# A change to a kernel

A Trainium2 kernel in raw Bass. Each change is traced through the code before it is run; then its result is given, and at the end why.

## The inputs

From the reference program:

~~~python
kernel_name = 'mk_adj_preln_d4_adj_r2_7baa1c'
~~~

The reference program's inputs, by name, type and shape:

~~~text
x: float32 [128, 64, 384]
adj: float32 [128, 64, 64]
L0_gnn_W_left: float32 [2, 384, 384]
L0_gnn_W_right: float32 [2, 384, 384]
L0_gnn_W_lin: float32 [2, 384, 384]
L0_gnn_b_lin: float32 [2, 384]
L0_gnn_ln_a: float32 [2, 384]
L0_gnn_ln_b: float32 [2, 384]
L1_gnn_Wq: float32 [384, 384]
L1_gnn_bq: float32 [384]
L1_gnn_Wk: float32 [384, 384]
L1_gnn_bk: float32 [384]
L1_gnn_Wv: float32 [384, 384]
L1_gnn_bv: float32 [384]
L1_gnn_beta: float32 []
L2_gnn_Wl: float32 [2, 384, 384]
L2_gnn_bl: float32 [2, 384]
L2_gnn_Ws: float32 [2, 384, 384]
L2_gnn_bs: float32 [2, 384]
L2_gnn_Wr: float32 [2, 384, 384]
L2_gnn_br: float32 [2, 384]
L2_gnn_ln_w: float32 [2, 384]
L2_gnn_ln_b: float32 [2, 384]
L3_gnn_Wq: float32 [384, 384]
L3_gnn_Wk: float32 [384, 384]
L3_gnn_Wv: float32 [384, 384]
L3_gnn_bv: float32 [384]
L3_gnn_Wo: float32 [384, 384]
L3_gnn_bo: float32 [384]
~~~

## The kernel

This version passes the check below. Parts that the changes do not touch are left out, as marked.

~~~python
from contextlib import ExitStack
import numpy as np
import concourse.bass as bass
from concourse import mybir
F32 = mybir.dt.float32
F32R = mybir.dt.float32r
ALU = mybir.AluOpType
ACT = mybir.ActivationFunctionType
AX = mybir.AxisListType
P = 128
S = 64
H = 384
C = H // P
B = 128
T = 4
# ... lines 16 to 32 left out
PHASES = [
    dict(kind="gnn", mats=(0, 1, 2), wT=2, wN=1, rows=(V_L0B0,), cols=(), norm=None, first=True, second=False),
    dict(kind="gnn", mats=(3, 4, 5), wT=2, wN=1, rows=(V_L0B1, V_L0A1, V_L0N1), cols=(V_L0A0, V_L0N0), norm=True,
         first=False, second=True),
    dict(kind="att1", mats=(7, 6, 8), wT=2, wN=1, rows=(V_BV,), cols=(V_BK, V_BQ), norm=None, first=False,
         second=False),
    dict(kind="gcn", mats=(9, 10, 11), wT=0, wN=3, rows=(V_BL0, V_BS0, V_BR0), cols=(), norm=None, first=True,
         second=False),
    dict(kind="gcn", mats=(12, 13, 14), wT=0, wN=3, rows=(V_BL1, V_BS1, V_BR1, V_G1, V_N1), cols=(V_G0, V_N0),
         norm=True, first=False, second=True),
    dict(kind="att3", mats=(16, 15, 17, 18), wT=2, wN=1, rows=(V_BV3, V_BO3), cols=(), norm=None, first=False,
         second=False),
]
COLS = [r for ph in PHASES for r in ph["cols"]]
class Group:
    def __init__(self, turn, p):
        self.turn, self.p = turn, p
    def __add__(self, d):
        return Group(self.turn, self.p + d)
    @property
    def par(self):
        return self.p % 2
    @property
    def index(self):
        return self.turn * 2 + self.p
    @property
    def slot(self):
        return ((self.turn + self.p // 2) % 2) * 2 + self.p % 2
class Steps:
    def __init__(self, sem):
        self.sem, self.per, self.base = sem, 4, LEAD
    def at(self, g, k):
        return g.turn * (2 * self.per) + (g.p * self.per + k + 1 + self.base)
    def next_phase(self):
        self.base += NG * self.per
class Loads:
    def __init__(self, sems):
        self.sems, self.base, self.used = sems, 1, True
    def sem(self, g):
        return self.sems[g.par]
    def at(self, g):
        return g.turn * 16 + 16 * (g.p // 2 + 1 + self.base)
    def next_phase(self):
        self.base += NG // 2 if self.used else 0
def graph_layers(nc, x_in, adj, w_all, v_all, v_cols, beta, masks, x_mid, z_mid, out):
    x_view = [t.rearrange("(g t p) f -> g p t f", p=P, t=T) for t in (x_in, x_mid, z_mid, out)]
# ... lines 79 to 81 left out
    with ExitStack() as ctx:
        def sb(name, shape, dt=F32):
            return ctx.enter_context(nc.sbuf_tensor(name, shape, dt))
        def sem(name):
            return ctx.enter_context(nc.semaphore(name))
# ... lines 87 to 90 left out
        rows = sb("rows", [P, 5, H])
        cols_all = sb("cols_all", [P, len(COLS), C])
        beta_sb = sb("beta_sb", [P, 1])
        halfs = sb("halfs", [P, 2, T])
        x_ring = sb("x_ring", [P, 4, T, H])
# ... lines 96 to 116 left out
        at = [0]
        def take(*shape):
            n = int(np.prod(shape))
            view = room[:, at[0]:at[0] + n]
            at[0] += n
            assert at[0] <= ROOM, at[0]
# ... lines 123 to 141 left out
        at[0] = 0
# ... lines 143 to 145 left out
        at[0] = 2 * C * GT
# ... lines 147 to 160 left out
        names = ("bn ag ve rstd nb z relu hi lo pp evac_t kxd kxa evac_n s stt mxr absr sub ex sm ri n0 n1 tp pt av o "
                 "olo y xr xb bm bm2 aup alt t1 t2 t3 um nm dd dg dT dT2 cx cc bs ba rp rr vv sq dn rc nbb z1 m1 m2 m3").split()
        st = {n: Steps(sem(f"{n}_done")) for n in names}
        ld = {n: Loads([sem(f"{n}_even"), sem(f"{n}_odd")]) for n in "x_in z_in adj_in adj_in2 stored".split()}
        settled = sem("settled")
        boot, mask_in, par_in = sem("boot"), sem("mask_in"), sem("par_in")
        col_in, w_in, w_split = sem("col_in"), sem("w_in"), sem("w_split")
        keys_clear, px_clear = sem("keys_clear"), sem("px_clear")
        init_done = sem("init_done")
        A = {n: s.at for n, s in st.items()}
        def done(ins, name):
            return ins.then_inc(st[name].sem, 1)
        def after(eng, name, g, k):
            eng.wait_ge(st[name].sem, A[name](g, k))
        def settle(eng):
            eng.sem_inc(settled, 1)
        def tile_at(g, u, one):
            if u < T:
                return [(g, u)]
            return [(g + 1, u - T)] if one else []
        def n_parts(ph):
            return ph["wT"] * C + ph["wN"] * T
        def set_per(ph):
            kind = ph["kind"]
            used = "relu hi lo pp evac_n s ex tp " + {
                "gnn": "evac_t aup alt t1 t2 t3 dd dT cx bs ba rp sq dn rc nbb z1 ",
                "gcn": "um nm dd dg dT dT2 cx cc bs ba rp rr vv sq nbb z1 ",
                "att1": "evac_t kxd kxa stt mxr sub sm ri n0 n1 pt av o y xr bm bm2 ",
                "att3": "evac_t kxd kxa stt mxr sub sm ri n0 n1 pt av o y xr absr rc olo xb ",
            }[kind]
            used += "" if ph["norm"] else "bn ag ve rstd nb z "
            used += "m1 m2 m3 xr " if ph["second"] else ""
# ... lines 193 to 196 left out
            ld["z_in"].used = bool(ph["norm"])
            ld["adj_in2"].used = not kind.startswith("att")
            st["pp"].per = C + n_parts(ph)
            st["evac_n"].per = ph["wN"] * T
            if kind == "gnn":
                st["evac_t"].per = ph["wT"] * C
# ... lines 203 to 206 left out
        def end_phase():
            for s in (*st.values(), *ld.values()):
                s.next_phase()
        def reset():
            for s in st.values():
                s.base = LEAD
            for s in ld.values():
                s.base = 1
        def phases():
            reset()
            for n, ph in enumerate(PHASES):
                set_per(ph)
                yield n, ph
                end_phase()
        def enter(eng, n):
            if n and not PHASES[n]["second"]:
# ... lines 223 to 229 stand in the diff
                    body(Group(turn, p), True, True)
            body(Group(LOOP, 0), True, False)
            body(Group(LOOP, 1), False, False)
        def evac_of_part(eng, ph, g, j):
            kind = ph["kind"]
            nT = ph["wT"] * C
            if j >= nT:
                after(eng, "evac_n", g, j - nT)
            elif kind == "gnn":
                after(eng, "evac_t", g, j)
            elif j >= C:
                after(eng, "evac_t", g, j - C)
            elif j < C - 1:
                after(eng, "kxd", g, j)
            else:
                after(eng, "kxa", g, 0)
        def par_total(n):
            return 16 * sum(len(p["rows"]) for p in PHASES[:n + 1])
        def w_total(n):
            return sum(len(p["mats"]) for p in PHASES[:n + 1])
        block = ctx.enter_context(nc.Block())
        @block.sync
        def _(sp):
            sp.wait_ge(boot, 1)
# ... lines 254 to 261 stand in the diff
                from_z = ph["norm"] is not None
                enter(sp, n)
                def load_x(src, g, index):
                    sp.wait_ge(ld["stored"].sem(g), ld["stored"].at(g + -4))
                    sp.dma_start(x_ring[:, bass.ds(g.slot, 1)].rearrange("p a t f -> p (a t) f"),
                                 src[bass.ds(index, 1)].rearrange("a p t f -> p (a t) f")).then_inc(
                                     ld["x_in"].sem(g), 16)
                def load_z(g, index):
                    after(sp, "pp", g + -1, C - 1)
                    sp.dma_start(z_sb[:], zs[bass.ds(index, 1)].rearrange("a p t f -> p (a t) f")).then_inc(
                        ld["z_in"].sem(g), 16)
                def load_adj(ph, g, index):
                    if ph["kind"].startswith("att"):
                        sp.dma_start(adjc[:, g.par], adjc_view[bass.ds(index, 1)].rearrange(
                            "a p t k -> p (a t) k")).then_inc(ld["adj_in"].sem(g), 16)
                    else:
                        for a in (0, 1):
                            sp.dma_start(adjx[a * S:(a + 1) * S, g.par, :, a * S:(a + 1) * S],
                                         adj_view[bass.ds(index, 1), a].rearrange("z q t k -> q (z t) k")).then_inc(
                                             (ld["adj_in"] if a == 0 else ld["adj_in2"]).sem(g), 16)
                def load_w(n, m):
                    first = w_total(n - 1) + m
                    if first:
                        sp.wait_ge(w_split, 2 * first)
                    sp.dma_start(w_raw[:], w_view[PHASES[n]["mats"][m]]).then_inc(w_in, 16)
                if n == 0:
                    load_w(n, 0)
# ... lines 289 to 294 stand in the diff
                for i, r in enumerate(ph["rows"]):
                    sp.dma_start(rows[:, i], v_all[r:r + 1, :].to_broadcast([P, H])).then_inc(par_in, 16)
                if n == 0:
                    load_adj(ph, Group(0, 0), 0)
                    load_adj(ph, Group(0, 1), 1)
                if from_z:
                    load_z(Group(0, 1), 1)
                    for g in (0, 1):
                        load_x(xs, Group(0, g), g)
                for g in (2, 3):
                    g_ = Group(0, g)
                    sp.wait_ge(ld["x_in"].sem(g_), ld["x_in"].at(g_ + -2))
                    load_x(xs, g_, g)
                def body(g, one, two):
                    if from_z and two:
                        load_z(g + 2, (g + 2).index)
                    after(sp, result_of(ph), g, T - 1)
                    dst = zs if ph["first"] else xd
                    sp.dma_start(dst[bass.ds(g.index, 1)].rearrange("a p t f -> p (a t) f"),
                                 x_ring[:, bass.ds(g.slot, 1)].rearrange("p a t f -> p (a t) f")).then_inc(
                                     ld["stored"].sem(g), 16)
                    if two:
                        load_adj(ph, g + 2, (g + 2).index)
                with sp.Fori(0, LOOP - 1) as turn:
# ... lines 319 to 322 left out
                nxt = PHASES[n + 1] if n + 1 < len(PHASES) else None
                for k in range(4):
# ... lines 325 to 329 left out
                    if nxt and k == 3:
                        for m in range(1, len(nxt["mats"])):
# ... lines 332 to 338 left out
            for par in (0, 1):
                sp.wait_ge(ld["stored"].sems[par], 16 * ld["stored"].base)
        @block.gpsimd
        def _(pool):
            for s in st.values():
                pool.sem_inc(s.sem, LEAD)
            for s in ld.values():
                for q in s.sems:
                    pool.sem_inc(q, 16)
            nc.gpsimd.memset(halfs[:, 0], 0.5).then_inc(boot, 1)
            nc.gpsimd.memset(halfs[:, 1], -0.5).then_inc(init_done, 1)
            nc.gpsimd.memset(adjx[:], 0.0).then_inc(init_done, 1)
            pool.wait_ge(init_done, 2)
            for n, ph in phases():
                kind = ph["kind"]
                pool.wait_ge(mask_in, 32)
                def norm_root(g):
                    after(pool, "ve", g, 0)
# ... lines 357 to 363 stand in the diff
                    for par in (0, 1):
                        nc.gpsimd.memset(k_x[:, par], 0.0).then_inc(keys_clear, 1)
                    def shift(g, t):
                        b = t % 2
                        after(pool, "mxr", g, t)
                        if kind == "att3":
                            after(pool, "absr", g, t)
                        after(pool, "n1", g, t - 1)
                        done(nc.gpsimd.tensor_tensor(s_sb[:, b], s_sb[:, b],
                                                     mx[:, b].unsqueeze(2).to_broadcast([P, HEADS, S]),
                                                     ALU.subtract), "sub")
                    def norm_low(g, t):
                        b = t % 2
                        after(pool, "ri", g, t)
                        after(pool, "tp", g, C * t - 1)
                        after(pool, "sub", g, t)
# ... lines 380 to 389 stand in the diff
                                norm_root(g + 2)
                                after(pool, "rstd", g + 2, 0)
                    shift(Group(0, 0), 0)
                    norm_low(Group(0, 0), 0)
                    shift(Group(0, 0), 1)
                else:
                    if kind == "gnn":
                        def upper(g):
                            pool.wait_ge(ld["adj_in"].sem(g), ld["adj_in"].at(g))
                            pool.wait_ge(ld["adj_in2"].sem(g), ld["adj_in2"].at(g))
                            after(pool, "t1", g + -2, T - 1)
# ... lines 401 to 403 left out
                    def root_of(g, t):
                        b = t % 2
                        after(pool, "ba" if kind == "gnn" else "vv", g, t)
                        after(pool, "dn" if kind == "gnn" else "z1", g, t - 2)
# ... lines 408 to 413 left out
                    def affine(g, t):
                        b = t % 2
                        if ph["second"]:
                            after(pool, "z1", g, t)
                            done(nc.gpsimd.tensor_tensor(y_sb[:, b], y_sb[:, b], rows[:, ph["wN"]], ALU.mult), "m1")
                            after(pool, "m1", g, t)
                            done(nc.gpsimd.tensor_tensor(y_sb[:, b], y_sb[:, b], rows[:, ph["wN"] + 1], ALU.add),
                                 "m2")
                            after(pool, "m2", g, t)
                            settle(pool)
                            done(nc.gpsimd.tensor_scalar(y_sb[:, b], y_sb[:, b], 0.0, None, ALU.max), "m3")
                            if t == 0:
                                pool.wait_ge(ld["x_in"].sem(g), ld["x_in"].at(g))
                            after(pool, "m3", g, t)
                            settle(pool)
                            x_t = x_ring[:, bass.ds(g.slot, 1), t].rearrange("p a f -> p (a f)")
                            done(nc.gpsimd.tensor_tensor(x_t, y_sb[:, b], x_t, ALU.add), "xr")
                    pool.wait_ge(par_in, par_total(n))
                    def body(g, one, two):
# ... lines 433 to 438 stand in the diff
                            if t == 1 and two and not ph["norm"]:
                                norm_root(g + 2)
                    if kind == "gnn":
                        upper(Group(0, 0))
                    root_of(Group(0, 0), 0)
                sweep(pool, body)
        @block.tensor
        def _(pe):
            pe.wait_ge(boot, 1)
            pe.wait_ge(mask_in, 32)
            ident = mask[:, K_ID]
            for n, ph in phases():
                kind = ph["kind"]
                nT, nP = ph["wT"] * C, n_parts(ph)
                def turn_h(g, first=False):
                    if ph["norm"]:
                        pe.wait_ge(ld["z_in"].sem(g), ld["z_in"].at(g))
                    else:
                        after(pe, "z", g, T - 1)
                    for c in range(C):
                        if c < 2:
                            if not first:
                                evac_of_part(pe, ph, g + -1, nP - 2 + c)
# ... lines 462 to 471 left out
                def project(g, j):
                    if j == 0:
                        after(pe, "lo", g, C - 1)
                    if j < 2:
                        after(pe, "relu", g, j + 1)
                    else:
                        evac_of_part(pe, ph, g, j - 2)
                    dst = pp[bank(g, C + j)]
                    k = 0
                    for c in range(C):
                        for wpart, hpart in ((w_hi, h_hi), (w_hi, h_lo), (w_lo, h_hi)):
                            if j < nT:
                                m, oc = divmod(j, C)
                                mm = nc.tensor.matmul(dst, wpart[:, m, c, oc * P:(oc + 1) * P], hpart[:, c, :],
                                                      start=(k == 0), stop=(k == 3 * C - 1))
                            else:
                                m, t = divmod(j - nT, T)
                                mm = nc.tensor.matmul(dst[:, 0:H], hpart[:, c, t * P:(t + 1) * P],
                                                      wpart[:, ph["wT"] + m, c, :],
                                                      start=(k == 0), stop=(k == 3 * C - 1))
                            k += 1
                    done(mm, "pp")
                if kind.startswith("att"):
# ... lines 495 to 507 left out
                    def turn_p(g, t, *cs):
                        if 0 in cs:
                            after(pe, "n0", g, t)
                            after(pe, "n1", g, t)
# ... lines 512 to 517 left out
                    def mix(g, t):
# ... lines 519 to 521 left out
                        after(pe, "olo" if kind == "att3" else "o", g, t - 1)
# ... lines 523 to 530 left out
                    def finish(g, t):
                        b = t % 2
                        after(pe, "xr", g, t - 1)
# ... lines 534 to 546 left out
                    def body(g, one, two):
                        def part(*js):
                            for j in js:
                                if one:
                                    project(g + 1, j)
                        def ahead(t):
                            for v in tile_at(g, t + 2, one):
                                score(*v)
                        for t in (0, 1, 2):
                            turn_p(g, t, 0, 1)
                            part(3 * t)
                            turn_p(g, t, 2)
                            ahead(t)
                            mix(g, t)
                            part(3 * t + 1, 3 * t + 2)
                            finish(g, t)
# ... lines 563 to 572 stand in the diff
                        b = t % 2
                        sc = scores[:, b * 512:(b + 1) * 512]
                        if kind == "gnn":
                            if t == 0:
                                after(pe, "evac_t", g, nT - 1)
                                pe.wait_ge(ld["adj_in"].sem(g), ld["adj_in"].at(g))
                                pe.wait_ge(ld["adj_in2"].sem(g), ld["adj_in2"].at(g))
                            after(pe, "t2", g, t - 2)
                            nc.tensor.transpose(sc[:, 2 * P:3 * P], adjx[:, g.par, t], ident)
                            for c in range(C):
                                mm = nc.tensor.matmul(sc[:, 0:2 * P], h_full[:, g.par, c, t * P:(t + 1) * P],
                                                      m_T[:, g.par, c, t].rearrange("p a k -> p (a k)"),
# ... lines 585 to 597 left out
                    def mix(g, t):
                        b = t % 2
                        if kind == "gnn":
# ... lines 601 to 603 left out
                            after(pe, "z1", g, t - 2)
# ... lines 605 to 614 left out
                    def body(g, one, two):
                        def part(*js):
                            for j in js:
                                if one:
                                    project(g + 1, j)
                        def ahead(t):
                            for v in tile_at(g, t + 2, one):
                                score(*v)
                        def turn_next(t):
                            for v in tile_at(g, t + 1, one):
                                turn_d(*v)
                        for t in (0, 1):
                            mix(g, t)
                            ahead(t)
                            part(3 * t)
                            turn_next(t)
                            part(3 * t + 1, 3 * t + 2)
                        mix(g, 2)
                        part(6)
                        ahead(2)
                        part(7)
                        turn_next(2)
                        part(8)
                        turn_next(3)
                        part(*range(9, nP))
                        if two:
                            turn_h(g + 2)
                        mix(g, 3)
# ... lines 643 to 651 stand in the diff
                if not kind.startswith("att"):
                    turn_d(Group(0, 0), 0)
                sweep(pe, body)
        @block.scalar
        def _(act):
            act.wait_ge(boot, 1)
            for n, ph in phases():
# ... lines 659 to 665 stand in the diff
                        return
                    if t == 0:
                        after(act, "nb", g, 0)
                        after(act, "pp", g + -1, C - 1)
                    settle(act)
                    done(nc.scalar.activation(z_sb[:, t], x_ring[:, bass.ds(g.slot, 1), t].rearrange(
                        "p a f -> p (a f)"), ACT.Identity, bias=negb[:, t:t + 1], scale=rstd[:, t:t + 1]), "z")
                def activate(g, c):
                    after(act, "pp", g, c)
                    if att:
                        after(act, "lo", g + -1, c)
                        dst = h_tmp[:, c]
# ... lines 678 to 680 left out
                    if ph["norm"]:
                        ins = nc.scalar.activation(dst, src, ACT.Relu, bias=cols[:, 1, c:c + 1],
                                                   scale=cols[:, 0, c:c + 1])
# ... lines 684 to 686 left out
                if att:
                    def keep_q(g, c):
                        after(act, "pp", g, 2 * C + c)
                        src = pp[(g.p * st["pp"].per + 2 * C + c) % 2]
                        if kind == "att1":
                            ins = nc.scalar.activation(q_T[:, g.par, c], src, ACT.Identity, bias=cols[:, 1, c:c + 1])
# ... lines 693 to 695 left out
                    def keep_k(g):
# ... lines 697 to 699 left out
                        for j in range(HC):
# ... lines 701 to 703 left out
                            if kind == "att1":
                                ins = nc.scalar.activation(dst, s3, ACT.Identity, bias=cols[r, 0, c:c + 1])
# ... lines 706 to 732 left out
                    def body(g, one, two):
                        def ahead(t):
                            for v in tile_at(g, t + 1, one):
                                exps(*v)
                        for t in range(T):
                            keep_p(g, t)
                            ahead(t)
# ... lines 740 to 753 left out
                else:
# ... lines 755 to 778 left out
                    def scaled(g, t):
# ... lines 780 to 782 left out
                        if ph["first"]:
                            dst = x_ring[:, bass.ds(g.slot, 1), t].rearrange("p a f -> p (a f)")
                            settle(act)
                        else:
                            after(act, "xr", g, t - 2)
                            dst = y_sb[:, b]
                        done(nc.scalar.activation(dst, src, ACT.Identity, bias=nscl[:, b:b + 1],
                                                  scale=scl[:, b:b + 1]), "z1")
                    def parts_of(g):
                        for j in range(ph["wT"] * C):
                            keep_m(g, j)
                    def body(g, one, two):
                        gnn = kind == "gnn" and one
                        def ahead(t):
                            for v in tile_at(g, t + 2, one):
                                exps(*v)
                        def keep_next(t):
                            for v in tile_at(g, t + 1, one):
                                keep_d(*v)
                        for t in (0, 1):
                            if gnn:
                                keep_m(g + 1, 3 * t)
                            ahead(t)
# ... lines 806 to 811 left out
                        ahead(2)
# ... lines 813 to 821 left out
                        ahead(3)
# ... lines 823 to 835 left out
                    activate(Group(0, 1), c)
                exps(Group(0, 0), 0)
                if not att:
                    exps(Group(0, 0), 1)
                    keep_d(Group(0, 0), 0)
                sweep(act, body)
        @block.vector
        def _(dve):
            dve.wait_ge(boot, 1)
            dve.wait_ge(mask_in, 32)
            for n, ph in phases():
# ... lines 847 to 853 stand in the diff
                        return
                    for half in halves:
                        if half == 0:
                            dve.wait_ge(ld["x_in"].sem(g), ld["x_in"].at(g))
                            after(dve, "ag", g, -1)
                            settle(dve)
                        for t in (2 * half, 2 * half + 1):
                            done(nc.vector.bn_stats(stats[:, t], x_ring[:, bass.ds(g.slot, 1), t].rearrange(
                                "p a f -> p (a f)")), "bn")
                        if half == 1:
                            after(dve, "bn", g, T - 1)
                            after(dve, "nb", g, -1)
                            settle(dve)
# ... lines 867 to 870 left out
                            done(nc.vector.tensor_scalar(ve[:], mv[:, :, 1], LN_EPS, None, ALU.add), "ve")
# ... lines 872 to 886 left out
                def keep_nat(g, i):
                    m, t = divmod(i, T)
                    k = C + ph["wT"] * C + i
# ... lines 890 to 892 left out
                    done(nc.vector.tensor_tensor(dst, src, rows[:, m], ALU.add), "evac_n")
                def split_w(n, m):
                    k = w_total(n - 1) + m + 1
                    dve.wait_ge(w_in, 16 * k)
                    nc.vector.tensor_copy(w_hi[:, m], w_raw[:]).then_inc(w_split, 1)
                    dve.wait_ge(w_split, 2 * k - 1)
                    nc.vector.tensor_tensor(w_lo[:, m], w_raw[:], w_hi[:, m].bitcast(F32),
                                            ALU.subtract).then_inc(w_split, 1)
                def next_w(g, t, one):
                    if one or n + 1 == len(PHASES):
                        return
                    if t == 0:
                        after(dve, "pp", g, st["pp"].per - 1)
# ... lines 906 to 914 stand in the diff
                        k = C + c
                        after(dve, "pp", g, k)
                        src = pp[(g.p * st["pp"].per + k) % 2]
                        for j in range(HC):
                            r = slice(j * HD, (j + 1) * HD)
                            dst = k_x[r, g.par, c, :, j]
                            s3 = src[r].rearrange("p (a k) -> p a k", k=S)
                            if kind == "att1":
                                ins = nc.vector.tensor_scalar(dst, s3, cols[r, 0, c:c + 1], None, ALU.add)
                            else:
                                ins = nc.vector.tensor_copy(dst, s3)
                        done(ins, "kxd")
                    def bias_of(g):
                        dve.wait_ge(ld["adj_in"].sem(g), ld["adj_in"].at(g))
                        if kind == "att1":
# ... lines 930 to 933 left out
                            done(nc.vector.scalar_tensor_tensor(
                                out=biasc[:, g.par].rearrange("p t k -> p (t k)"),
                                in0=adjc[:, g.par].rearrange("p t k -> p (t k)"), scalar=beta_sb[:, 0:1],
                                in1=biasm[:].rearrange("p t k -> p (t k)"), op0=ALU.mult, op1=ALU.add), "bm2")
                            after(dve, "bm2", g, 0)
                    def soft_a(g, t):
# ... lines 940 to 944 left out
                        after(dve, "n1", g, t - 2)
                        done(nc.vector.scalar_tensor_tensor(
                            out=s_sb[:, b], in0=scores[:, 0:HEADS * S].rearrange("p (h k) -> p h k", k=S),
                            scalar=scale, in1=bias[:, g.par, t].unsqueeze(1).to_broadcast([P, HEADS, S]),
                            op0=ALU.mult, op1=ALU.add), "stt")
                        after(dve, "stt", g, t)
                        done(nc.vector.tensor_reduce(mx[:, b], s_sb[:, b], AX.X, ALU.max), "mxr")
                        if kind == "att3":
                            done(nc.vector.tensor_reduce(am[:, b], s_sb[:, b], AX.X, ALU.max,
                                                         apply_absolute_value=True), "absr")
                    def soft_b(g, t):
                        b = t % 2
                        after(dve, "ex", g, t)
                        done(nc.vector.tensor_reduce(sums[:, b], s_sb[:, b], AX.X, ALU.add), "sm")
                        after(dve, "sm", g, t)
                        if kind == "att1":
                            done(nc.vector.reciprocal(rinv[:, b], sums[:, b]), "ri")
                        else:
                            done(nc.vector.reciprocal(sums[:, b], sums[:, b]), "rc")
# ... lines 964 to 969 stand in the diff
                                                     rinv[0:S, b].unsqueeze(2).to_broadcast([S, HEADS, S]),
                                                     ALU.mult), "n0")
                    def low_o(g, t):
                        if kind == "att3":
                            b = t % 2
                            after(dve, "o", g, t)
                            done(nc.vector.tensor_tensor(o_lo[:, b], ob[:, 0:H], o_hi[:, b].bitcast(F32),
                                                         ALU.subtract), "olo")
                    def add_x(g, t):
# ... lines 979 to 989 stand in the diff
                        for i in range(T):
                            keep_nat(g, i)
                    def body(g, one, two):
                        def ahead_a(t):
                            for v in tile_at(g, t + 2, one):
                                soft_a(*v)
# ... lines 996 to 1005 stand in the diff
                        if two:
                            stats_of(g + 2, 0, 1)
                        add_x(g, 0)
# ... lines 1009 to 1014 stand in the diff
                        add_x(g, 1)
                        next_w(g, 1, one)
                        if one:
# ... lines 1018 to 1023 stand in the diff
                        if one:
                            keep_nat(g + 1, 2)
                        add_x(g, 2)
                        next_w(g, 2, one)
                        if one:
# ... lines 1029 to 1034 stand in the diff
                        ahead_a(3)
                        add_x(g, 3)
                        next_w(g, 3, one)
                else:
                    def soft_a(g, t):
                        b = t % 2
                        sc = scores[:, b * 512:(b + 1) * 512]
                        after(dve, "s", g, t)
                        if kind == "gnn":
                            done(nc.vector.tensor_tensor(low[:, b], sc[:, 2 * P:3 * P], mask[:, K_LOW], ALU.mult),
                                 "alt")
                            after(dve, "aup", g, 0)
# ... lines 1047 to 1053 left out
                            done(nc.vector.tensor_tensor(u_sb[:, b], v1, v2, ALU.add), "t3")
                        else:
                            after(dve, "ex", g, t - 2)
                            done(nc.vector.scalar_tensor_tensor(out=u_sb[:, b], in0=sc[:, 0:P], scalar=1.0 / TEMPER,
                                                                in1=mask[:, K_OFF], op0=ALU.mult, op1=ALU.add), "um")
# ... lines 1059 to 1061 left out
                    def soft_b(g, t):
                        b = t % 2
                        if t == 0:
                            dve.wait_ge(ld["adj_in"].sem(g), ld["adj_in"].at(g))
                            dve.wait_ge(ld["adj_in2"].sem(g), ld["adj_in2"].at(g))
# ... lines 1067 to 1069 left out
                        done(nc.vector.tensor_tensor_reduce(out=d_sb[:, b], in0=e_sb[:, b], in1=adjx[:, g.par, t],
                                                            scale=1.0, scalar=0.0, op0=ALU.mult, op1=ALU.add,
                                                            accum_out=dsum[:, b:b + 1]), "dd")
                        if kind == "gcn":
                            after(dve, "dd", g, t)
                            after(dve, "dg", g, t - 1)
                            done(nc.vector.tensor_tensor_reduce(out=junk, in0=d_sb[:, b], in1=mask[:, K_ID],
                                                                scale=1.0, scalar=0.0, op0=ALU.mult, op1=ALU.add,
# ... lines 1078 to 1086 left out
                    def ctx_a(g, t):
# ... lines 1088 to 1091 left out
                        if kind == "gcn":
                            after(dve, "z1", g, t - 2)
                            done(nc.vector.scalar_tensor_tensor(out=c_sb[:, b], in0=lin3[:, g.par, 1, t],
                                                                scalar=diag[:, b1], in1=src, op0=ALU.mult,
                                                                op1=ALU.add), "cc")
# ... lines 1097 to 1102 left out
                        settle(dve)
                        done(nc.vector.bn_aggr(bmv[:, b], bstats[:, b]), "ba")
                        if kind == "gnn":
                            after(dve, "dn", g, t - 2)
                            done(nc.vector.tensor_scalar(rden[:, b1], dsum[:, b1], 1e-10, 1e-3, ALU.add, ALU.mult),
                                 "rp")
                        else:
                            done(nc.vector.scalar_tensor_tensor(out=rden[:, b1], in0=esum[:, b1], scalar=1e-10,
                                                                in1=dsum[:, b1], op0=ALU.mult, op1=ALU.add), "rp")
# ... lines 1112 to 1116 left out
                            done(nc.vector.scalar_tensor_tensor(out=rden2[:, b1], in0=rden[:, b1], scalar=1e-12,
                                                                in1=bmv[:, b, 1:2], op0=ALU.mult, op1=ALU.add), "vv")
                    def ctx_b(g, t):
# ... lines 1120 to 1122 left out
                        if kind == "gnn":
                            after(dve, "rp", g, t)
                            done(nc.vector.scalar_tensor_tensor(out=den[:, b1], in0=root[:, b1], scalar=UNBIAS,
                                                                in1=rden[:, b1], op0=ALU.mult, op1=ALU.add), "dn")
                            after(dve, "dn", g, t)
                            after(dve, "z1", g, t - 2)
                            done(nc.vector.reciprocal(scl[:, b1], den[:, b1]), "rc")
                            after(dve, "rc", g, t)
                        after(dve, "z1", g, t - 2)
# ... lines 1132 to 1137 left out
                    def body(g, one, two):
                        nT = ph["wT"] * C
                        def nat(*js):
                            for j in js:
                                if one and j >= nT:
                                    keep_nat(g + 1, j - nT)
                        def ahead_a(t):
                            for v in tile_at(g, t + 2, one):
                                soft_a(*v)
                        def ahead_b(t):
                            for v in tile_at(g, t + 1, one):
                                soft_b(*v)
                        def keep_next(t):
                            for v in tile_at(g, t + 1, one):
# ... lines 1152 to 1177 left out
                        ahead_b(3)
                        nat(8)
                        keep_next(3)
                        nat(*range(9, n_parts(ph)))
                        if two:
                            for c in range(C):
                                split(g + 2, c)
                        ctx_a(g, 3)
                        ahead_a(3)
                        ctx_b(g, 3)
                        next_w(g, 3, one)
                stats_of(Group(0, 0), 0, 1)
# ... lines 1190 to 1198 stand in the diff
                    dve.wait_ge(keys_clear, 2 * n_att - 1)
                dve.wait_ge(par_in, par_total(n))
                parts_of(Group(0, 0))
                if att:
                    dve.wait_ge(keys_clear, 2 * n_att)
                for c in range(C):
                    split(Group(0, 1), c)
# ... lines 1206 to 1211 stand in the diff
                    keep_d(Group(0, 0), 0)
                sweep(dve, body)
def _masks():
    r = np.arange(P)
    same = (r[:, None] // S) == (r[None, :] // S)
    m = np.zeros((5, P, P), np.float32)
    m[K_ID] = np.eye(P)
    m[K_UP] = same & (r[None, :] >= r[:, None])
    m[K_LOW] = same & (r[None, :] < r[:, None])
    m[K_SUP] = same & (r[None, :] > r[:, None])
    m[K_OFF] = np.where(same, 0.0, OFF_BLOCK)
    return m
def kernel(**inputs):
# ... lines 1225 to 1229 left out
    mats = []
    for l in (0, 1):
        mats += [a["L0_gnn_W_left"][l].T, a["L0_gnn_W_right"][l].T, a["L0_gnn_W_lin"][l].T]
    mats += [a["L1_gnn_Wq"], a["L1_gnn_Wk"], a["L1_gnn_Wv"]]
    for l in (0, 1):
        mats += [a["L2_gnn_Wl"][l].T, a["L2_gnn_Ws"][l].T, a["L2_gnn_Wr"][l].T]
    mats += [a["L3_gnn_Wq"].T, a["L3_gnn_Wk"].T, a["L3_gnn_Wv"].T, a["L3_gnn_Wo"].T]
# ... lines 1237 to 1243 left out
    arrays = {
        "x_in": _np.ascontiguousarray(a["x"].reshape(B * S, H)),
        "adj": _np.ascontiguousarray(a["adj"]),
        "w_all": _np.ascontiguousarray(_np.stack(mats)),
        "v_all": _np.ascontiguousarray(_np.stack(vecs)),
        "v_cols": _np.ascontiguousarray(_np.stack(vecs).reshape(-1, C, P).transpose(0, 2, 1)),
# ... lines 1250 to 1260 left out
~~~

## The check

Each version is built for the chip and then run in the instruction-level simulator with its race detector on. The run must end, and the outputs must be finite and agree with the reference within bounds. A version can fail by a data race, a semaphore race, a deadlock, NaN or inf, wrong values, a read of memory that it has not written, or a refusal by the build. The simulator fills memory that was never written with NaN and refuses most reads of bytes that still belong to an earlier tile.

## Change 1, to the kernel above

~~~diff
--- before.py
+++ after.py
@@ -223,7 +223,7 @@
                 result = st[result_of(PHASES[n - 1])]
                 eng.wait_ge(result.sem, result.base)
         def result_of(ph):
-            return "z1" if ph["first"] else "xb" if ph["kind"] == "att3" else "xr"
+            return "z1" if ph["first"] else "xr"
         def sweep(eng, body):
             with eng.Fori(0, LOOP) as turn:
                 for p in (0, 1):
@@ -254,8 +254,6 @@
             sp.dma_start(x_ring[:, 0], x_view[0][0]).then_inc(ld["x_in"].sem(Group(0, 0)), 16)
             sp.dma_start(mask[:], masks.rearrange("m p f -> p m f")).then_inc(mask_in, 16)
             sp.dma_start(beta_sb[:], beta.to_broadcast([P, 1])).then_inc(mask_in, 16)
-            for i, r in enumerate(COLS):
-                sp.dma_start(cols_all[:, i], v_cols[r]).then_inc(col_in, 16)
             for n, ph in phases():
                 xs, zs = x_view[0 if n < 2 else 1], x_view[2]
                 xd = x_view[3] if n == len(PHASES) - 1 else x_view[1]
@@ -289,6 +287,8 @@
                     load_x(xs, Group(0, 1), 1)
                     for m in range(1, len(ph["mats"])):
                         load_w(n, m)
+                    for i, r in enumerate(COLS):
+                        sp.dma_start(cols_all[:, i], v_cols[r]).then_inc(col_in, 16)
                 sp.wait_ge(init_done, 2)
                 if ph["second"]:
                     after(sp, "evac_n", Group(0, -1), st["evac_n"].per - 1)
@@ -357,7 +357,8 @@
                     after(pool, "z", g, -1)
                     done(nc.gpsimd.tensor_tensor(rstd[:], ve[:], halfs[:, 1], ALU.pow), "rstd")
                 if not ph["norm"]:
-                    norm_root(Group(0, 0))
+                    if n == 0 or not PHASES[n - 1]["second"]:
+                        norm_root(Group(0, 0))
                     norm_root(Group(0, 1))
                 enter(pool, n)
                 if kind.startswith("att"):
@@ -380,10 +381,20 @@
                         done(nc.gpsimd.tensor_tensor(px[S:P, :, S:P], s_sb[S:P, b],
                                                      rinv[S:P, b].unsqueeze(2).to_broadcast([S, HEADS, S]),
                                                      ALU.mult), "n1")
+                    def add_bias(g, t, one):
+                        if kind == "att3":
+                            if t == 0:
+                                pool.wait_ge(ld["x_in"].sem(g), ld["x_in"].at(g))
+                                after(pool, "z", g, T - 1)
+                            after(pool, "n1", *(tile_at(g, t + 1, one) or [(g, t)])[0])
+                            settle(pool)
+                            x_t = x_ring[:, bass.ds(g.slot, 1), t].rearrange("p a f -> p (a f)")
+                            done(nc.gpsimd.tensor_tensor(x_t, x_t, rows[:, 1], ALU.add), "xb")
                     def body(g, one, two):
                         for t in range(T):
                             for v in tile_at(g, t + 1, one):
                                 norm_low(*v)
+                            add_bias(g, t, one)
                             for v in tile_at(g, t + 2, one):
                                 shift(*v)
                             if t == 0 and two:
@@ -433,6 +444,8 @@
                         for t in range(T):
                             for v in tile_at(g, t + 1, one):
                                 root_of(*v)
+                            if t == T - 1 and not one and ph["second"]:
+                                norm_root(g + 1)
                             affine(g, t)
                             if kind == "gnn" and t == 0 and one:
                                 upper(g + 1)
@@ -563,10 +576,10 @@
                         turn_p(g, 3, 0, 1)
                         part(9)
                         turn_p(g, 3, 2)
+                        ahead(3)
                         mix(g, 3)
                         if two:
                             turn_h(g + 2)
-                        ahead(3)
                         finish(g, 3)
                 else:
                     def score(g, t):
@@ -643,9 +656,11 @@
                         ahead(3)
                 turn_h(Group(0, 0), first=True)
                 enter(pe, n)
+                for j in range(nP):
+                    m = j // C if j < nT else ph["wT"] + (j - nT) // T
+                    pe.wait_ge(w_split, 2 * (w_total(n - 1) + m + 1))
+                    project(Group(0, 0), j)
                 pe.wait_ge(w_split, 2 * w_total(n))
-                for j in range(nP):
-                    project(Group(0, 0), j)
                 turn_h(Group(0, 1))
                 score(Group(0, 0), 0)
                 score(Group(0, 0), 1)
@@ -659,7 +674,8 @@
                 kind = ph["kind"]
                 att = kind.startswith("att")
                 n_att = {"att1": 1, "att3": 2}.get(kind)
-                act.wait_ge(col_in, 16 * len(COLS))
+                if ph["cols"]:
+                    act.wait_ge(col_in, 16 * len(COLS))
                 cols = cols_all[:, COLS.index(ph["cols"][0]):] if ph["cols"] else None
                 def normed(g, t):
                     if ph["norm"]:
@@ -847,7 +863,8 @@
                 kind = ph["kind"]
                 att = kind.startswith("att")
                 n_att = {"att1": 1, "att3": 2}.get(kind)
-                dve.wait_ge(col_in, 16 * len(COLS))
+                if ph["cols"]:
+                    dve.wait_ge(col_in, 16 * len(COLS))
                 cols = cols_all[:, COLS.index(ph["cols"][0]):] if ph["cols"] else None
                 def stats_of(g, *halves):
                     if ph["norm"]:
@@ -906,9 +923,6 @@
                     for m in range(len(PHASES[n + 1]["mats"])):
                         if min(m, T - 1) == t:
                             split_w(n + 1, m)
-                if n == 0:
-                    for m in range(len(ph["mats"])):
-                        split_w(0, m)
                 if att:
                     scale = SCALE1 if kind == "att1" else SCALE3
                     def keep_k(g, c):
@@ -964,6 +978,8 @@
                             after(dve, "rc", g, t)
                             done(nc.vector.scalar_tensor_tensor(out=rinv[:, b], in0=am[:, b], scalar=0.0,
                                                                 in1=sums[:, b], op0=ALU.is_gt, op1=ALU.mult), "ri")
+                    def norm_up(g, t):
+                        b = t % 2
                         after(dve, "ri", g, t)
                         after(dve, "tp", g, C * t - 1)
                         done(nc.vector.tensor_tensor(px[0:S, :, 0:S], s_sb[0:S, b],
@@ -979,11 +995,10 @@
                         x_t = x_ring[:, bass.ds(g.slot, 1), t].rearrange("p a f -> p (a f)")
                         if t == 0:
                             dve.wait_ge(ld["x_in"].sem(g), ld["x_in"].at(g))
+                        if kind == "att3":
+                            after(dve, "xb", g, t)
                         after(dve, "y", g, t)
                         done(nc.vector.tensor_tensor(x_t, yb[:, 0:H], x_t, ALU.add), "xr")
-                        if kind == "att3":
-                            after(dve, "xr", g, t)
-                            done(nc.vector.tensor_tensor(x_t, x_t, rows[:, 1], ALU.add), "xb")
                     def parts_of(g):
                         keep_k(g, 0)
                         keep_k(g, 1)
@@ -996,10 +1011,14 @@
                         def ahead_b(t):
                             for v in tile_at(g, t + 1, one):
                                 soft_b(*v)
+                        def ahead_n(t):
+                            for v in tile_at(g, t + 1, one):
+                                norm_up(*v)
                         if one:
                             keep_k(g + 1, 0)
                         ahead_b(0)
                         low_o(g, 0)
+                        ahead_n(0)
                         if one:
                             keep_k(g + 1, 1)
                         ahead_a(0)
@@ -1009,6 +1028,7 @@
                         next_w(g, 0, one)
                         ahead_b(1)
                         low_o(g, 1)
+                        ahead_n(1)
                         ahead_a(1)
                         if two:
                             shift_of(g + 2)
@@ -1018,6 +1038,7 @@
                             keep_nat(g + 1, 0)
                         ahead_b(2)
                         low_o(g, 2)
+                        ahead_n(2)
                         ahead_a(2)
                         if one:
                             keep_nat(g + 1, 1)
@@ -1029,6 +1050,7 @@
                             keep_nat(g + 1, 3)
                         ahead_b(3)
                         low_o(g, 3)
+                        ahead_n(3)
                         if two:
                             for c in range(C):
                                 split(g + 2, c)
@@ -1190,9 +1212,14 @@
                 shift_of(Group(0, 0))
                 stats_of(Group(0, 1), 0, 1)
                 enter(dve, n)
+                if n == 0:
+                    split_w(0, 0)
                 for c in range(C):
                     split(Group(0, 0), c)
                 shift_of(Group(0, 1))
+                if n == 0:
+                    for m in range(1, len(ph["mats"])):
+                        split_w(0, m)
                 if att:
                     nc.vector.memset(px[:], 0.0).then_inc(px_clear, 1)
                     dve.wait_ge(px_clear, n_att)
@@ -1206,6 +1233,7 @@
                 soft_a(Group(0, 0), 0)
                 if att:
                     soft_b(Group(0, 0), 0)
+                    norm_up(Group(0, 0), 0)
                 soft_a(Group(0, 0), 1)
                 if not att:
                     soft_b(Group(0, 0), 0)
~~~

### Trace

1. The hunks, in order.
   - `result_of` for att3 becomes "xr".
   - SP moves the `cols_all` DMAs (`col_in`) after phase 0's weight loads.
   - Pool skips `norm_root(Group(0, 0))` in phases that follow a "second" phase. The last body of that earlier phase calls `norm_root(g + 1)` instead (`ve`, `rstd`).
   - Pool gains `add_bias`, which touches `x_ring`, `rows[:, 1]` and "xb".
   - PE moves `ahead(3)` before `mix(g, 3)`.
   - PE waits on `w_split` per part.
   - ACT and DVE wait on `col_in` only in phases with cols.
   - DVE moves phase 0's `split_w`.
   - DVE splits `norm_up` ("n0") out of `soft_b`.
   - DVE `add_x` waits for "xb" and drops its own bias add.

2. `result_of`. In att3 `add_x` now ends with "xr", after waiting for "xb". The store's `after(sp, result_of(ph), g, T - 1)` therefore covers both adds. att3 is phase 5, the last, so no `enter` uses its result. This closes.

3. Cols. The SP order in phase 0 is now load_w(0,0), x(0,1), load_w(0,1), load_w(0,2), then the cols. Phase 0 has `cols=()`, so neither ACT nor DVE waits there. COLS has 6 entries, and phases 1, 2 and 4 wait for 96, the full total, so partial completions of several DMAs cannot satisfy it. Phase 3 and phase 5 read no `cols`: `activate` uses them only under `ph["norm"]`, and the keep functions only in att1.

4. Does the later `split_w` close a cycle in phase 0? SP's load_w(0,1) waits `w_split` >= 2, and DVE issues split_w(0,0) after stats(0,0), shift(0,0) and stats(0,1).
   - stats(0,1) needs x(0,1), which SP loads before load_w(0,1). Its `stored` threshold is 16*(-2+1+1) = 0.
   - shift(0,0) needs Pool's rstd, which needs "ve", which comes from stats(0,0), and `mask_in`, loaded earlier.
   - `split(Group(0, 0), c)` needs relu from z and PE's turn_h, with no weights involved.
   - shift(0,1) needs rstd(0,1), which follows z(0,0).
   - split_w(0,1) and split_w(0,2) then meet SP's loads at `w_in` 32 and 48.

   No cycle appears.

5. PE weight waits. Phase 0 has nT = 6 and nP = 10: j = 0..2 wait for 2, j = 3..5 for 4, j = 6..9 for 6. Each matrix contributes two increments, hi then lo, in DVE order. Parts from j = 8 on wait for `evac_n`, which DVE issues in `parts_of` after all splits. Splits write `w_hi[:, m]` for a later m while PE reads an earlier m, so the slices are disjoint. In att3 the parts reach m = 2, and the total wait, still present, covers the fourth matrix before `finish`.

6. The early `norm_root(g + 1)`. The last body has g = Group(LOOP, 1), so g + 1 = Group(LOOP, 2) under a phase with `norm=True`. Do its thresholds equal the next phase's? "ve", "rstd" and "z" are absent from `used` there. The code setting `per` is partly left out, but these counters receive no increments in that phase, and `next_phase` adds `NG * per`; the passing version's later waits stay right only with per = 0. Then `at(g, 0)` = base + 1 and `at(g, -1)` = base, exactly what Group(0,0) gives in the next phase. The increment also lands in the same place in Pool's order.

7. Can that wait deadlock? Pool now stops for the next phase's "ve" before `affine(g, 3)`, so xr(15,3) is withheld.
   - DVE must finish its last body. `root_of(g, 3)` was issued by Pool at t = 2. Of "xr", ACT's scaled(g,3) waits only for xr(g,1). ctx_b(g,3) waits for z1(g,1).
   - `next_w` needs matrices loaded at SP's k = 3. DVE's next_w(g,1) already needs matrix 1 before tile 3's context, so that load cannot lie behind xr(15,3) in the passing version.
   - stats_of(0,0) needs the next phase's x in slot 0. Group 12 (turn 6, p 0) holds slot 0 and is stored at k = 0. The line that issues the load is in the omitted tail. Printed lines do not put it behind group 15's store.

   Every printed dependency is met without affine(15,3). The omitted load keeps some doubt.

8. `add_bias` data. Who fills `rows[:, 1]` before Pool reads it? att3's Pool branch has no `par_in` wait. Pool's `shift` waits "mxr", however, and DVE issues `soft_a` after `dve.wait_ge(par_in, par_total(n))`, so V_BO3 has landed by way of DVE. For `x_ring`, Pool waits x_in(g) and z(g,3). z follows "nb" and thus the statistics reads, so both earlier readers are finished. DVE's `add_x` waits xb(g,t), ordering the in-place write before its read. The operands are both [P,H] in SBUF on GpSimd, the same form as `affine` uses; no PSUM is touched.

9. `add_bias` order. For t = 3 with one true it waits n1(g+1,0), which Pool has just issued. For the last group the fallback is (g,3), also already issued. DVE's add_x(g,t) needs xb(g,t), behind norm_low(g,t+1), which needs ri(g,t+1) from ahead_b(t), tp(g,t) and sub(g,t+1). All are issued earlier on their engines. shift(g,t+2) follows, needing mxr from ahead_a(t), before add_x(g,t) on DVE.

10. `norm_up` after `low_o`. Does o(g,t) need n0(g,t+1)? PE's mix(g,t) follows turn_p(g,t), which needs n0(g,t) from the previous iteration, and score(g,t+2), which needs soft_a(g,t+1), also earlier. So DVE may wait for o(g,t) first. n0(g,t+1) keeps its waits for "ri" and "tp". The first tile calls `norm_up(Group(0, 0), 0)` right after `soft_b`. `s_sb` is overwritten by soft_a(t+2) only after s(t+2), which PE issues behind turn_p(t) and its wait on n0(t), and n1(t) is waited for.

11. `ahead(3)` before `mix(g, 3)`. It issues score(g+1,1), which needs the scores buffer released by soft_a(g+1,0), issued in ahead_a(2). The projections 0..9 of g+1 precede it after part(9). DVE reaches low_o(g,3) without needing mix(g,3) earlier, and tiles 0..2 already score before mixing. The order of "s" increments is unchanged.

12. Weighing. The riskiest new access is Pool's read of `rows[:, 1]` and in-place add on `x_ring`; `after(pool, "mxr", g, t)` and `after(pool, "z", g, T - 1)` close it. The early root wait is the remaining deadlock risk, through the omitted SP tail. No printed line gives a failure, and the forecast is a pass.

Verdict before the run: it passes the check (chance of passing: 80 in 100).

### Result

The version passed the check.

## Why change 1 passed

A near version failed with a data race:

~~~text
RaceCondition: Serialization hazard (Pool instruction with Q7 core 4 reading SBUF partitions 64-79 then Pool instruction with Q7 core 0 reading SBUF partitions 64-79): the earlier instruction is Pool instruction #1001 and engine Pool is only synchronized with Pool instructions through #1000 when the current instruction issues; two Q7 cores both reading, or both writing, the same 16 SBUF partitions at the same time can corrupt data and hang the Pool engine (seen on trn2 hardware). Make the Pool engine wait for the earlier instruction's completion before it issues the current one.
Earlier instruction:
[cut]
~~~

From that version to this one:

~~~diff
--- before.py
+++ after.py
@@ -382,10 +382,10 @@
                                                      rinv[S:P, b].unsqueeze(2).to_broadcast([S, HEADS, S]),
                                                      ALU.mult), "n1")
-                    def add_bias(g, t):
+                    def add_bias(g, t, one):
                         if kind == "att3":
                             if t == 0:
                                 pool.wait_ge(ld["x_in"].sem(g), ld["x_in"].at(g))
                                 after(pool, "z", g, T - 1)
-                            after(pool, "n1", g, t)
+                            after(pool, "n1", *(tile_at(g, t + 1, one) or [(g, t)])[0])
                             settle(pool)
                             x_t = x_ring[:, bass.ds(g.slot, 1), t].rearrange("p a f -> p (a f)")
@@ -393,7 +393,7 @@
                     def body(g, one, two):
                         for t in range(T):
-                            add_bias(g, t)
                             for v in tile_at(g, t + 1, one):
                                 norm_low(*v)
+                            add_bias(g, t, one)
                             for v in tile_at(g, t + 2, one):
                                 shift(*v)
~~~

The place most easily broken is where `add_bias` sits among Pool's attention instructions. `add_bias` and `shift` start at partition 0, so core 4 serves partitions 64-79. The "n1" product works on `S:P`, starting at 64, so core 0 serves them. The message states the deciding rule: two Q7 cores may not read, or write, the same 16 partitions unsynchronised. The Trainium skill's GPSIMD page likewise says consecutive Pool instructions are no barrier between cores.

In the near version `add_bias(g, t)` stood directly before `norm_low`. The waits of `norm_low`, `after(pool, "sub", g, t)` included, reach only the earlier `shift`. Likely #1000 is that `shift` and #1001 the "xb" add; the cut message does not name them.

In this version `norm_low(g, t+1)` comes first. `after(pool, "n1", *(tile_at(g, t + 1, one) or [(g, t)])[0])` makes the add wait for it, covering core 0 before core 4. A `shift` then follows the add, and the next `norm_low` waits for that shift's "sub". Each core finishes its share of the add before its share of the shift. In the last group no `shift` follows at t = 2 and 3, but no `norm_low` follows those adds either. The `norm_root` at t = 0 is closed by `after(pool, "rstd", g + 2, 0)`.

On a chip. No chip run of this version is shown, and a pass in the simulator leaves that open.

The trace in hindsight. The forecast was right. One sentence of step 6 is false: the early "rstd" increment does not land in the same place in Pool's order, since it now comes before the last `affine(g, 3)`; only its count is unchanged, and step 7 reasons from the new place. Step 9 decided the key place only in part: it quoted the wait on n1(g+1,0) for t = 3 and checked for deadlock, but never compared the start partitions of "xb" and "n1". Step 12 named the read of `rows[:, 1]` as riskiest, while the near run broke on core overlap. Steps 6 and 7 rested on left-out lines: the `per` of "ve", "rstd" and "z", and SP's tail. The pass settles in the simulator that the early `norm_root(g + 1)` neither hangs nor meets a wrong count, and that the moved weight splits and column loads close no cycle.

To carry over. When a GpSimd instruction is added between others, compare start partitions with its Pool neighbours on both sides; where the same 16 partitions fall to different cores, find the wait that covers the immediately earlier instruction, directly or through a later one with the same core map.
